# A change to a kernel

A Trainium2 kernel in raw Bass. Each change is traced through the code before it is run; then its result is given, and at the end why.

## The inputs

From the reference program:

~~~python
kernel_name = 'mk_rec_standalone_d1_rec_r8_469b24'
~~~

The reference program's inputs, by name, type and shape:

~~~text
r_dense: float32 [2048, 13]
r_sparse: int32 [2048, 26]
L0_rec_embed_tables: float32 [26, 12500, 32]
L0_rec_att_w_w: float32 [32, 8]
L0_rec_att_w_b: float32 [8]
L0_rec_att_d_w: float32 [8, 1]
L0_rec_att_d_b: float32 [1]
L0_rec_fin_w: float32 [45, 1]
L0_rec_fin_b: float32 [1]
~~~

## The kernel

This version passes the check below. Parts that the changes do not touch are left out, as marked.

~~~python
from contextlib import ExitStack
import concourse.bass as bass
from concourse import mybir
P = 128
G = 4
COL_TILES = 4
PAIRS_C = 4
PAIRS_G = COL_TILES * PAIRS_C
TILE = P // COL_TILES
GROUPS_B = 8
ROWS_G = P // GROUPS_B
PAIRS_B = GROUPS_B * PAIRS_G
RING = 4
HIDDEN = 6
BATCH = 4
ROWS_SP = 32
SP_FIELD = 24
TILES_SP = (1, 2, 2, 1)
PLACED = 2
SP_PLACE = 21
SP_FIRST = 13
LOOK = (3, 9, 15, 19)
CHUNKS = 7
CHUNK_ROWS = 14
PART_ROWS = CHUNKS * CHUNK_ROWS
CHUNK_DT = mybir.dt.float16
PARTS = 2
HALVES = (slice(0, 4), slice(4, 7))
TILE_FIELDS = (1, 2, 4, 5, 6, 8, 9, 10, 11, 13, 14, 16, 18, 20, 22)
TILE_FIELDS_LAST = tuple(range(1, 13))
ONEHOTS = 3
CHUNK_BLOCKS = 4
CHUNK_FIELDS = {0: 1, 1: 6, 2: 11, 3: 17}
ROW_FIELDS = {0: 2, 1: 8, 2: 13, 3: 19}
ROW_DT = mybir.dt.bfloat16
FAR = -2.0 ** 127
SPLIT_FIELD = {2: 4, 3: 8}
DMA_SCRATCH = 8192
DIRECT_LAST = 21
FINALS_HOME_FIELD, LATE_EXP_FIELD, LATE_SUMS_FIELD = 2, 3, 5
FIRST_FIELDS = 13
def layout(n_fields, n_dense):
    at, cols = 0, {}
    for name, width in (("offset", n_fields), ("w", TILE), ("fin", GROUPS_B * TILE), ("d", 2 * TILE), ("bias_a", 1),
                        ("bias_s", 1), ("dense_w", n_dense), ("fin_b", 1), ("ident", P),
                        ("look_chunk", CHUNKS), ("look_row", CHUNK_ROWS), ("row_here", 1)):
        cols[name] = slice(at, at + width)
        at += width
    return cols, at
def attention_fm(nc, dense, sparse, tables, params, look_index, sp_index, chunk_numbers, row_numbers, out):
    f32, i32, f32r = mybir.dt.float32, mybir.dt.int32, mybir.dt.float32r
    ALU, ACT, AX = mybir.AluOpType, mybir.ActivationFunctionType, mybir.AxisListType
    B, F = sparse.shape
    assert P * CHUNKS <= 2 ** 11
    V, D = tables.shape[1:]
    N_DENSE = dense.shape[1]
    T = B // P
    QUADS = T // G
    PAIRS = F * (F - 1) // 2
    GROUPS = -(-PAIRS // PAIRS_G)
    BANKS = -(-GROUPS // GROUPS_B)
    FULL = BANKS - 1
    LAST = PAIRS - (GROUPS - 1) * PAIRS_G
    LAST_C = -(-LAST // COL_TILES)
    EARLY_PAIRS = FULL * PAIRS_B
    END_GROUPS = GROUPS - FULL * GROUPS_B
    WIDTH = (GROUPS - 1) * PAIRS_G + LAST_C * COL_TILES
    COPIES = F - 1
    LOOKS = len(LOOK)
    assert P * PART_ROWS >= V and P * PART_ROWS - V <= V and LOOK[-1] < F - 1 and CHUNK_ROWS * D <= PAIRS_C * P
    TILES_Q = LOOKS * G
    TILES = QUADS * TILES_Q
    assert len(TILE_FIELDS) + 1 == TILES_Q and len(TILE_FIELDS_LAST) == TILES_Q - G and CHUNK_BLOCKS == LOOKS
    def place_of(tile):
        return tile // TILES_Q, tile % TILES_Q // G, tile % G
    def tiles_beside(q, f):
        if f == 0:
            return list(range(G)) if q == 0 else []
        at = G + q * TILES_Q
        fields = TILE_FIELDS + (F,) if q < QUADS - 1 else TILE_FIELDS_LAST
        return [at + k for k, beside in enumerate(fields) if beside == f and at + k < TILES]
    for q in range(QUADS):
        for f in range(1, F):
            for tile in tiles_beside(q, f):
                of, n, g = place_of(tile)
                assert f + 1 < LOOK[n] if of == q else of == q + 1 and LOOK[n] < f
    SHARED_LAST = next(f for f in range(F) if f * (f + 1) // 2 >= (GROUPS_B + 1) * PAIRS_G) - 3
    look_bank, shared_through = [], []
    for q in range(QUADS):
        for f in range(F + 1):
            for tile in tiles_beside(q, f):
                look_bank.append(1 if f <= SHARED_LAST and look_bank and look_bank[-1] == 0 else 0)
        shared_through.append(max(tile for tile in range(len(look_bank)) if look_bank[tile]) + 1)
    def taken_before(tile):
        return max([t + 1 for t in range(tile) if look_bank[t] == look_bank[tile]], default=0)
    def gathers_of(f):
        if f in LOOK:
            return 0
        return G - PLACED if f == SP_FIELD else G
    PLACED_COLS = slice((G - PLACED) * D, G * D)
    assert FIRST_FIELDS <= SP_FIRST < SP_PLACE < SP_FIELD and len(TILES_SP) == QUADS and max(TILES_SP) <= PLACED
    assert SP_FIELD not in LOOK
    assert G * D == P and B % (P * G) == 0 and RING < GROUPS and 1 < END_GROUPS
    pieces = []
    for f in range(F):
        a, end = f * (f - 1) // 2, f * (f + 1) // 2
        while a < end:
            b = min(end, (a // PAIRS_G + 1) * PAIRS_G)
            pieces.append((f, a, b))
            a = b
    PIECES = len(pieces)
    def pieces_before_field(f):
        return sum(1 for piece in pieces if piece[0] < f)
    def pieces_through_group(g):
        return sum(1 for piece in pieces if piece[1] < (g + 1) * PAIRS_G)
    def groups_of(f):
        first, end = f * (f - 1) // 2 // PAIRS_G, f * (f + 1) // 2 // PAIRS_G
        return list(range(first, GROUPS if f == F - 1 else end)) if f else []
    batch_ends = [gr for gr in range(GROUPS) if gr == GROUPS - 1 or
                  gr % BATCH == BATCH - 1 and gr < FULL * GROUPS_B or
                  gr == GROUPS - 4]
    assert groups_of(F - 1) == [GROUPS - 3, GROUPS - 2, GROUPS - 1] and groups_of(F - 2) == [GROUPS - 4]
    BATCHES = len(batch_ends)
    def batches_through_group(gr):
        return 1 + sum(1 for end in batch_ends if end < gr)
    def place(gr):
        return gr % BATCH * 2 + gr % GROUPS_B // BATCH
    EARLY_FIELD = 1 + next(f for f in range(F) if FULL * GROUPS_B in groups_of(f))
    assert EARLY_FIELD < F - 1
    def pairs_c(gr):
        return PAIRS_C if gr < GROUPS - 1 else LAST_C
    def turned_by_dve(q, f):
        return f == F - 1 or q == QUADS - 1 and f >= DIRECT_LAST
    copies = [(q, f) for q in range(QUADS) for f in range(1, F) if not turned_by_dve(q, f)]
    cols, _ = layout(F, N_DENSE)
    ctx = ExitStack()
    with ctx:
        def sb(name, shape, dt=f32):
            return ctx.enter_context(nc.sbuf_tensor(name, shape, dt))
        def psum(name, shape):
            return ctx.enter_context(nc.psum_tensor(name, shape, f32))
        def sem(name):
            return ctx.enter_context(nc.semaphore(name))
        par = sb("par", [P, params.shape[1]])
        ids = sb("ids", [P, T, F], i32)
        clamped = sb("clamped", [P, T, F])
        rows_first = sb("rows_first", [P, G, FIRST_FIELDS], i32)
        rows = sb("rows", [P, T, F], i32)
        emb = sb("emb", [P, F, G * D])
        emb_placed = sb("emb_placed", [P, QUADS, PLACED * D])
        sp_ids = sb("sp_ids", [T, P], i32)
        sp_rows = sb("sp_rows", [T, P], i32)
        look_parts = sb("look_parts", [P, LOOKS, CHUNKS, PARTS, CHUNK_ROWS * D], f32r)
        index = sb("index", [QUADS * LOOKS * G, P], i32)
        index_chunk = sb("index_chunk", [QUADS * LOOKS * G, P], CHUNK_DT)
        spread = sb("spread", [QUADS * LOOKS * G, G], CHUNK_DT)
        chunk_of = sb("chunk_of", [P, CHUNK_BLOCKS, G * P], CHUNK_DT)
        index_row = sb("index_row", [QUADS * LOOKS * G, P], ROW_DT)
        row_hot = sb("row_hot", [CHUNK_ROWS, CHUNK_BLOCKS, G * P], ROW_DT)
        far = sb("far", [CHUNK_ROWS, CHUNK_ROWS, D], ROW_DT)
        onehot = sb("onehot", [P, ONEHOTS, CHUNKS, P], f32r)
        emb_t = sb("emb_t", [P, COPIES, P])
        ring = sb("ring", [P, RING, PAIRS_C, COL_TILES, P])
        hidden = sb("hidden", [P, HIDDEN, PAIRS_C * P])
        shared = sb("shared", [P, 2 * PAIRS_C * P + 2 * G * WIDTH])
# ... lines 166 to 168 left out
        raw_group = {0: 2, 1: 0, 2: 2}
        raw = [ring[:, raw_group[n]:raw_group[n] + 2].rearrange("p r c j b -> p (r c j b)")[:, 0:PART_ROWS * D]
               if n in raw_group else shared[:, 0:PART_ROWS * D] for n in range(LOOKS)]
        raw = [cut.rearrange("p (c x) -> p c x", c=CHUNKS) for cut in raw]
        expd = score[:, :, 0:PAIRS]
        wrap, moved = (score[:].rearrange("p g e -> p (g e)")[:, i * T * F:(i + 1) * T * F].rearrange(
            "p (t f) -> p t f", f=F) for i in range(2))
        index_clamped, index_wrap, index_part = (
            final[0:QUADS * LOOKS * G].rearrange("p g e -> p (g e)")[:, G * P + i * P:G * P + (i + 1) * P] for i in range(3))
        sp_clamped, sp_wrap = (score[0:T].rearrange("p g e -> p (g e)")[:, i * P:(i + 1) * P] for i in range(2))
        neg_max = sb("neg_max", [P, G])
# ... lines 180 to 196 left out
        prob = sb("prob", [P, T])
        turned = [psum(f"turned{i}", [P, PAIRS_C, P]) for i in range(2)]
        first = [psum(f"first{i}", [P, PAIRS_C * P]) for i in range(2)]
        sums_s = psum("sums_s", [P, PAIRS_C * P])
        sums_f = psum("sums_f", [P, PAIRS_C * P])
        back = psum("back", [P, PAIRS_C, P])
        back_end = first[1][:].rearrange("p (c b) -> p c b", b=P)
        assert GROUPS % 2 == 1
        looked_own = psum("looked_own", [P, PAIRS_C * P])
        looked_rows = [bank[:, 0:CHUNK_ROWS * D] for bank in (looked_own[:], back[:].rearrange("p c b -> p (c b)"))]
        chunk_first = first[0][:, 0:G * P]
        raw_copy = [bank[:, 0:CHUNK_ROWS * D] for bank in (sums_s, first[1])]
        chunk_here = [turned[i][:, 2, 0:CHUNKS] for i in range(2)]
        ids_first_in = sem("ids_first_in")
        ids_in = sem("ids_in")
        offsets_in = sem("offsets_in")
        par_in = sem("par_in")
        feats_in = sem("feats_in")
        rows_steps = sem("rows_steps")
        rows_first_ready = sem("rows_first_ready")
        rows_ready = sem("rows_ready")
        sp_ids_in = sem("sp_ids_in")
        sp_steps = sem("sp_steps")
        sp_rows_ready = sem("sp_rows_ready")
        sp_gathered = [sem(f"sp_gathered{i}") for i in range(sum(TILES_SP))]
        placed_gathered = sem("placed_gathered")
        placed = sem("placed")
        gathered = [sem(f"gathered{f}") for f in range(F)]
        transposed = sem("transposed")
        turned_made = sem("turned_made")
        look_table_in = [sem(f"look_table_in{n}") for n in range(len(LOOK))]
        look_table_first_in = sem("look_table_first_in")
        look_raw_copied = sem("look_raw_copied")
        look_high_made = [sem(f"look_high_made{n}") for n in range(len(LOOK))]
        look_low_made = [sem(f"look_low_made{n}") for n in range(len(LOOK))]
        spread_made = sem("spread_made")
        chunk_first_spread = sem("chunk_first_spread")
        index_in = sem("index_in")
        index_steps = sem("index_steps")
        index_chunk_made = sem("index_chunk_made")
        chunk_numbers_home = sem("chunk_numbers_home")
        chunk_of_first_in = sem("chunk_of_first_in")
        chunk_of_in = [sem(f"chunk_of_in{i}") for i in range(CHUNK_BLOCKS)]
        chunk_here_made = sem("chunk_here_made")
        index_row_made = sem("index_row_made")
        row_numbers_home = sem("row_numbers_home")
        rows_of_first_in = sem("rows_of_first_in")
        rows_of_in = [sem(f"rows_of_in{i}") for i in range(CHUNK_BLOCKS)]
# ... lines 245 to 248 left out
        look_taken = sem("look_taken")
        pieces_done = sem("pieces_done")
        first_done = sem("first_done")
        relu_done = sem("relu_done")
        scores_done = sem("scores_done")
        finals_done = sem("finals_done")
        second_s_done = sem("second_s_done")
        second_f_done = sem("second_f_done")
# ... lines 257 to 281 left out
        def scores_in_bank(places):
            return back[:].rearrange("p c (e g j) -> p e g c j", g=G, j=COL_TILES)[:, places]
        def finals_in_bank(places, bank):
            return bank.rearrange("p c (j e g) -> p e g c j", e=GROUPS_B, g=G)[:, places]
        every = slice(0, GROUPS_B)
        end_whole = slice(0, GROUPS_B, 2)
        end_last = slice(place(GROUPS - 1), place(GROUPS - 1) + 1)
        assert END_GROUPS == BATCH + 1
        def pairs_of(tile, gr, n):
            cut = tile[:, :, gr * PAIRS_G:(gr + n) * PAIRS_G]
            return cut.rearrange("p g (e c j) -> p e g c j", c=PAIRS_C, j=COL_TILES)
        def chunk_numbers_of(block, n=1):
            rows = chunk_numbers[block:block + n].rearrange("k x -> (k x)").unsqueeze(0)
            return rows.broadcast_to((P, n * G * P))
        def row_numbers_of(block, n=1):
            rows = row_numbers[block:block + n].rearrange("k x -> (k x)").unsqueeze(0)
            return rows.broadcast_to((CHUNK_ROWS, n * G * P))
        def ends_early_bank(q, gr):
            return q == QUADS - 1 and gr == FULL * GROUPS_B - 1
        block = ctx.enter_context(nc.Block())
        @block.sync
        def _(sp):
            by_tile = sparse.rearrange("(p t) f -> p t f", t=T)
            sp.dma_start(ids[:, 0:G], by_tile[:, 0:G]).then_inc(ids_first_in, 16)
            sp.dma_start(ids[:, G:], by_tile[:, G:]).then_inc(ids_in, 16)
            sp.dma_start(index[:], look_index).then_inc(index_in, 16)
            sp.dma_start(sp_ids[:], sp_index).then_inc(sp_ids_in, 16)
            stacked = tables.rearrange("f v d -> (f v) d")
            def load_table(n):
                rows_n = stacked[LOOK[n] * V:LOOK[n] * V + P * PART_ROWS].rearrange(
                    "(p c i) d -> p c (i d)", p=P, c=CHUNKS)
                if n == 0:
                    sp.dma_start(raw[n][:, HALVES[0]], rows_n[:, HALVES[0]]).then_inc(look_table_first_in, 16)
                    sp.dma_start(raw[n][:, HALVES[1]], rows_n[:, HALVES[1]]).then_inc(look_table_in[n], 16)
                else:
                    sp.dma_start(raw[n], rows_n).then_inc(look_table_in[n], 16)
# ... lines 318 to 321 left out
            for q in range(QUADS):
                for i in range(PLACED - TILES_SP[q], PLACED):
                    t = q * G + G - PLACED + i
                    for p in range(0, P, ROWS_SP):
# ... lines 326 to 335 left out
                        for k in range(ROWS_SP):
                            sp.dma_start(emb_placed[p + k:p + k + 1, q, i * D:(i + 1) * D],
                                         stacked[bass.ds(at[k], 1), :]).then_inc(sp_gathered[tiles], 16)
                    tiles += 1
            sp.wait_ge(prob_done, 1)
# ... lines 341 to 343 left out
        def _(pool):
            stacked = tables.rearrange("f v d -> (f v) d")
            pool.wait_ge(rows_first_ready, 1)
            for q in range(QUADS):
                for f in range(F):
# ... lines 349 to 360 left out
                    for g in range(gathers_of(f)):
                        if q == 0 and f < FIRST_FIELDS:
                            row, at = rows_first[:, g, f:f + 1], f * V * D
                        else:
                            row, at = rows[:, q * G + g, f:f + 1], 0
                        pool.indirect_dma_start(
                            emb[:, f, g * D:(g + 1) * D], None, stacked, bass.IndirectOffsetOnAxis(ap=row, axis=0),
                            element_offset=at,
                        ).then_inc(gathered[f], 16)
        @block.tensor
        def _(pe):
# ... lines 372 to 378 left out
            for g in range(G):
                row = spread[:, g:g + 1].broadcast_to((QUADS * LOOKS * G, P))
                mm = nc.tensor.matmul(chunk_first[:, g * P:(g + 1) * P], row, index_chunk[:], start=True, stop=True)
            mm.then_inc(chunk_first_spread, 1)
            for q in range(QUADS):
                def look_up(tile):
# ... lines 385 to 390 left out
                    for k in range(PARTS):
                        for c in range(CHUNKS):
                            if of == 0 and g == 0 and k == 0 and c in (HALVES[0].start, HALVES[1].start):
                                pe.wait_ge(look_high_made[n], 1 if c == 0 else 2)
                            if of == 0 and g == 0 and k == 1:
                                pe.wait_ge(look_low_made[n], c + 1)
# ... lines 397 to 399 left out
                        pe.wait_ge(row_hot_made, of * LOOKS + n + 1)
                    if tile == 0:
                        pe.wait_ge(far_made, 1)
                    mm = nc.tensor.matmul(looked_rows[look_bank[tile]], row_hot[:, n, g * P:(g + 1) * P],
                                          far[:].rearrange("k i d -> k (i d)"), start=False, stop=True)
                    mm.then_inc(looked, 1)
                def beside(f):
                    for tile in tiles_beside(q, f):
                        look_up(tile)
                def first_products(gr):
                    pe.wait_ge(pieces_done, q * PIECES + pieces_through_group(gr))
                    if gr >= 2:
                        pe.wait_ge(relu_done, q * GROUPS + (gr - 1))
                    if gr == 1 and q:
                        pe.wait_ge(final_done, q * BANKS)
                    n = pairs_c(gr)
                    for j in range(COL_TILES):
                        mm = nc.tensor.matmul(first[gr % 2][j * TILE:(j + 1) * TILE, 0:n * P], w,
                                              ring[:, gr % RING, 0:n, j, :], start=True, stop=True)
                    mm.then_inc(first_done, 1)
                def final_products(gr):
                    n, e = gr // GROUPS_B, gr % GROUPS_B
                    if e == 0 and n:
                        pe.wait_ge(second_f_done, q * FULL + n)
                    row = fin[:, place(gr), :]
                    for j in range(COL_TILES):
                        mm = nc.tensor.matmul(sums_f[j * TILE:(j + 1) * TILE, 0:pairs_c(gr) * P], row,
                                              ring[:, gr % RING, 0:pairs_c(gr), j, :], start=e == 0,
                                              stop=e == GROUPS_B - 1 or gr >= GROUPS - 2, skip_group_check=True)
                    mm.then_inc(finals_done, 1)
                def score_products(batch):
                    first_gr, end = batch_ends[batch - 1] + 1 if batch else 0, batch_ends[batch]
                    n = first_gr // GROUPS_B
                    pe.wait_ge(relu_done, q * GROUPS + (end + 1))
                    if first_gr % GROUPS_B == 0 and n:
                        pe.wait_ge(second_s_done, q * BANKS + n)
                    for gr in range(first_gr, end + 1):
                        tile, half = place(gr) // 2, place(gr) % 2
                        cut = slice(0, pairs_c(gr) * P)
                        mm = nc.tensor.matmul(sums_s[tile * TILE:(tile + 1) * TILE, cut], d_sel[:, half, :],
                                              hidden[:, gr % HIDDEN, cut], start=half == 0,
                                              stop=half == 1 or gr >= FULL * GROUPS_B, skip_group_check=True)
                    mm.then_inc(scores_done, 1)
                def finals_back(n):
                    if n < FULL:
                        pe.wait_ge(second_f_done, q * FULL + (n + 1))
                        if n:
                            pe.wait_ge(score_done, q * FULL + n)
                        else:
                            pe.wait_ge(look_taken, shared_through[q])
                    else:
                        pe.wait_ge(second_f_end_done, q + 1)
                    home = back if n < FULL else back_end
                    for c in range(PAIRS_C):
                        mm = nc.tensor.transpose(home[:, c, :], second_f[:, c * P:(c + 1) * P], ident)
                    mm.then_inc(back_f_done, 1)
                def scores_back(n):
                    pe.wait_ge(second_s_done, q * BANKS + (n + 1))
                    if n < FULL:
                        pe.wait_ge(final_done, q * BANKS + (n + 1))
                    for c in range(PAIRS_C):
                        mm = nc.tensor.transpose(back[:, c, :], second_s[:, c * P:(c + 1) * P], ident)
                    mm.then_inc(back_s_done, 1)
                beside(0)
                for f in range(1, F - 1):
                    done = groups_of(f)
                    for gr in done:
                        if gr == done[-1]:
                            beside(f)
                        first_products(gr)
                        turns = gr and gr % GROUPS_B == 0 and not ends_early_bank(q, gr - 1)
                        if turns:
                            finals_back(gr // GROUPS_B - 1)
                        if gr - 1 in batch_ends and not ends_early_bank(q, gr - 1):
                            score_products(batch_ends.index(gr - 1))
                        final_products(gr)
                        if turns:
                            scores_back(gr // GROUPS_B - 1)
                        if ends_early_bank(q, gr):
                            score_products(batch_ends.index(gr))
                            finals_back(FULL - 1)
                            scores_back(FULL - 1)
                    if not done:
                        beside(f)
                score_products(BATCHES - 2)
                first_products(GROUPS - 3)
                final_products(GROUPS - 3)
                first_products(GROUPS - 2)
                first_products(GROUPS - 1)
                final_products(GROUPS - 2)
                score_products(BATCHES - 1)
                final_products(GROUPS - 1)
# ... lines 492 to 495 left out
        def _(act):
# ... lines 497 to 506 left out
            def make_high(n, part):
                act.wait_ge(look_table_first_in if n == 0 and part == 0 else look_table_in[n], 16)
                nc.scalar.activation(look_parts[:, n, HALVES[part], 0, :], raw[n][:, HALVES[part]], ACT.Copy
                                     ).then_inc(look_high_made[n], 1)
            def copy_raw(n):
                for c in range(CHUNKS):
                    copy = n * CHUNKS + c
                    if copy >= 2:
                        act.wait_ge(look_low_made[(copy - 2) // CHUNKS], (copy - 2) % CHUNKS + 1)
                    nc.scalar.activation(raw_copy[copy % 2], raw[n][:, c], ACT.Copy).then_inc(look_raw_copied, 1)
            make_high(0, 0)
            make_high(0, 1)
# ... lines 519 to 529 left out
            for q in range(QUADS):
                def relu_group(gr):
                    act.wait_ge(first_done, q * GROUPS + (gr + 1))
                    if gr >= HIDDEN:
                        act.wait_ge(scores_done, q * BATCHES + batches_through_group(gr - HIDDEN))
                    cut = slice(0, pairs_c(gr) * P)
                    nc.scalar.activation(hidden[:, gr % HIDDEN, cut], first[gr % 2][:, cut], ACT.Relu,
                                         bias=par[:, cols["bias_a"]]).then_inc(relu_done, 1)
                def copy_finals(n):
                    act.wait_ge(finals_done, q * GROUPS + (n + 1) * GROUPS_B)
                    if n:
                        act.wait_ge(back_f_done, q * BANKS + n)
                    nc.scalar.activation(second_f[:], sums_f[:], ACT.Copy).then_inc(second_f_done, 1)
                def copy_scores(n):
                    act.wait_ge(scores_done, q * BATCHES + batches_through_group(min((n + 1) * GROUPS_B, GROUPS) - 1))
                    if n:
                        act.wait_ge(back_s_done, q * BANKS + n)
                    nc.scalar.activation(second_s[:], sums_s[:], ACT.Identity,
                                         bias=par[:, cols["bias_s"]]).then_inc(second_s_done, 1)
                def exponentiate_late(of):
                    act.wait_ge(max_done, of + 1)
                    for g in range(G):
                        nc.scalar.activation(expd[:, g, EARLY_PAIRS:], score[:, g, EARLY_PAIRS:PAIRS], ACT.Exp,
                                             bias=neg_max[:, g:g + 1],
                                             accum_out=late[:, 0, g:g + 1]).then_inc(late_exp_done, 1)
                        if g == 1:
                            act.wait_ge(rise_done, of + 1)
                            nc.scalar.activation(fade[:], rise[:], ACT.Exp).then_inc(fade_done, 1)
                def finals_home(n, of=q):
                    act.wait_ge(back_f_done, of * BANKS + (n + 1))
                    whole = GROUPS_B if n < FULL else END_GROUPS - 1
                    mv = nc.scalar.activation(pairs_of(final, n * GROUPS_B, whole),
                                              finals_in_bank(every, back[:]) if n < FULL else finals_in_bank(end_whole, back_end), ACT.Copy)
                    if n == FULL:
                        end = final[:, :, (GROUPS - 1) * PAIRS_G:].rearrange("p g (c j) -> p g c j", j=COL_TILES)
                        mv = nc.scalar.activation(end, finals_in_bank(end_last, back_end)[:, 0, :, 0:LAST_C, :], ACT.Copy)
                    mv.then_inc(final_done, 1)
                def scores_home(n):
                    act.wait_ge(back_s_done, q * BANKS + (n + 1))
                    nc.scalar.activation(pairs_of(score, n * GROUPS_B, GROUPS_B), scores_in_bank(every),
                                         ACT.Copy).then_inc(score_done, 1)
                def exponentiate_early():
                    act.wait_ge(early_max_done, q + 1)
                    for g in range(G):
                        nc.scalar.activation(expd[:, g, 0:EARLY_PAIRS], score[:, g, 0:EARLY_PAIRS], ACT.Exp,
                                             bias=neg_max_early[:, g:g + 1],
                                             accum_out=early[:, 0, g:g + 1]).then_inc(early_exp_done, 1)
                def place_rows():
                    act.wait_ge(placed_gathered, (QUADS * PLACED - sum(TILES_SP)) * 16)
                    for i in range(sum(TILES_SP[:q]), sum(TILES_SP[:q + 1])):
                        act.wait_ge(sp_gathered[i], P * 16)
                    nc.scalar.activation(emb[:, SP_FIELD, PLACED_COLS], emb_placed[:, q, :], ACT.Copy
                                         ).then_inc(placed, 1)
                def load_chunks(n):
                    block = (q + 1) * LOOKS + n
                    if block < QUADS * LOOKS:
                        act.wait_ge(onehot_made, (block - LOOKS + 1) * G)
                        act.dma_start(chunk_of[:, n], chunk_numbers_of(block)).then_inc(chunk_of_in[n], 16)
                def load_rows(n):
                    block = (q + 1) * LOOKS + n
                    if block < QUADS * LOOKS:
                        act.wait_ge(looked, (block - LOOKS + 1) * G)
                        act.dma_start(row_hot[:, n], row_numbers_of(block)).then_inc(rows_of_in[n], 16)
                def copy_turned(f):
                    if (q, f) in copies:
                        act.wait_ge(transposed, q * F + (f + 1))
                        if q or f > 1:
                            act.wait_ge(pieces_done, q * PIECES + pieces_before_field(2 if f == 2 else f - 1))
                        nc.scalar.activation(turned[f % 2][:, 0, :], emb_t[:, f, :], ACT.Copy).then_inc(turned_made, 1)
                copy_turned(1)
                for f in range(1, F):
                    if f == SP_PLACE:
                        place_rows()
                    copy_turned(f + 1)
                    if q and f == FINALS_HOME_FIELD:
                        finals_home(FULL, q - 1)
                    if q and f == LATE_EXP_FIELD:
                        exponentiate_late(q - 1)
                    for n in range(LOOKS):
                        if f == CHUNK_FIELDS[n]:
                            load_chunks(n)
                        if f == ROW_FIELDS[n]:
                            load_rows(n)
                    if q == 0:
                        for n in range(2, LOOKS):
                            for part in range(len(HALVES)):
                                if f == SPLIT_FIELD[n] - 1:
                                    make_high(n, part)
                            if f == SPLIT_FIELD[n] - 1:
                                copy_raw(n)
                    done = groups_of(f)
                    for gr in done:
# ... lines 622 to 624 left out
                        if gr % GROUPS_B == GROUPS_B - 1:
                            copy_finals(gr // GROUPS_B)
                        if gr and gr % GROUPS_B == 0 and not ends_early_bank(q, gr - 1):
                            finals_home(gr // GROUPS_B - 1)
                            copy_scores(gr // GROUPS_B - 1)
# ... lines 630 to 634 left out
                copy_scores(FULL)
                if q < QUADS - 1:
                    act.wait_ge(finals_done, (q + 1) * GROUPS)
                    act.wait_ge(back_f_done, q * BANKS + FULL)
                    nc.scalar.activation(second_f[:], sums_f[:], ACT.Copy).then_inc(second_f_end_done, 1)
                else:
                    finals_home(FULL)
                    exponentiate_late(q)
# ... lines 643 to 645 left out
        def _(dve):
# ... lines 647 to 655 left out
            dve.wait_ge(par_in, 16)
            nc.vector.tensor_copy(spread[:], par[0:QUADS * LOOKS * G, cols["ident"]][:, 0:G]).then_inc(spread_made, 1)
            dve.wait_ge(index_in, 16)
            nc.vector.tensor_scalar(index_clamped[:], index[:], float(-V), float(V - 1), ALU.max, ALU.min
                                    ).then_inc(index_steps, 1)
            dve.wait_ge(index_steps, 1)
# ... lines 662 to 684 left out
            def make_onehot(tile, f):
                of, n, g = place_of(tile)
                if g == 0 and tile:
                    make_row_hot(of, n)
                numbers, here = chunk_of[:, n, g * P:(g + 1) * P], chunk_here[f % 2]
                if of == 0 and n == 0:
                    dve.wait_ge(chunk_first_spread, 1)
                    numbers, here = chunk_first[:, g * P:(g + 1) * P], par[:, cols["look_chunk"]]
                elif of == 0:
                    dve.wait_ge(chunk_of_first_in, 16)
                else:
                    dve.wait_ge(chunk_of_in[n], of * 16)
                if tile >= ONEHOTS:
                    dve.wait_ge(looked, tile - ONEHOTS + 1)
                shape = (P, CHUNKS, P)
                nc.vector.tensor_tensor(onehot[:, tile % ONEHOTS], numbers.unsqueeze(1).broadcast_to(shape),
                                        here.unsqueeze(2).broadcast_to(shape), ALU.is_equal).then_inc(onehot_made, 1)
            def make_row_hot(of, n):
                if of == 0:
                    dve.wait_ge(rows_of_first_in, 16)
                else:
                    dve.wait_ge(rows_of_in[n], of * 16)
                nc.vector.tensor_scalar(row_hot[:, n], row_hot[:, n], par[0:CHUNK_ROWS, cols["row_here"]], None,
                                        ALU.is_equal).then_inc(row_hot_made, 1)
            def make_low(n, part):
                dve.wait_ge(look_high_made[n], part + 1)
                for c in range(HALVES[part].start, HALVES[part].stop):
                    copy = n * CHUNKS + c
                    dve.wait_ge(look_raw_copied, copy + 1)
                    nc.vector.tensor_tensor(look_parts[:, n, c, 1, :], raw_copy[copy % 2],
                                            look_parts[:, n, c, 0, :], ALU.subtract).then_inc(look_low_made[n], 1)
# ... lines 716 to 735 left out
            for here in chunk_here:
                nc.vector.tensor_copy(here, par[:, cols["look_chunk"]]).then_inc(chunk_here_made, 1)
            dve.wait_ge(chunk_here_made, 2)
            dve.wait_ge(feats_in, 16)
            dense_w = par[:, cols["dense_w"]].unsqueeze(1).broadcast_to((P, T, N_DENSE))
            nc.vector.tensor_tensor(feats_w[:], feats[:], dense_w, ALU.mult).then_inc(linear_steps, 1)
            dve.wait_ge(linear_steps, 1)
            nc.vector.tensor_reduce(linear[:], feats_w[:], AX.X, ALU.add).then_inc(linear_steps, 1)
            dve.wait_ge(linear_steps, 2)
            nc.vector.tensor_scalar(linear_b[:], linear[:], par[:, cols["fin_b"]], None, ALU.add).then_inc(linear_steps, 1)
            for q in range(QUADS):
                def turn_field(f):
                    if f in LOOK:
                        dve.wait_ge(look_taken, q * TILES_Q + (LOOK.index(f) + 1) * G)
                    if gathers_of(f):
                        dve.wait_ge(gathered[f], (q + 1) * (16 * gathers_of(f)))
                    if f == SP_FIELD:
                        dve.wait_ge(placed, q + 1)
                    if turned_by_dve(q, f):
                        dve.wait_ge(pieces_done, q * PIECES + pieces_before_field(f - 1))
                        tr = nc.vector.transpose(turned[f % 2][:, 0, :], emb[:, f, :])
                    if f < COPIES:
                        tr = nc.vector.transpose(emb_t[:, f, :], emb[:, f, :])
                    tr.then_inc(transposed, 1)
                def take_looked(tile):
                    of, n, g = place_of(tile)
                    dve.wait_ge(looked, tile + 1)
                    nc.vector.tensor_reduce(emb[:, LOOK[n], g * D:(g + 1) * D],
                                            looked_rows[look_bank[tile]].rearrange("p (i d) -> p d i", d=D), AX.X, ALU.max
                                            ).then_inc(look_taken, 1)
                def pair_products(f, a, b):
                    gr, at = a // PAIRS_G, a % PAIRS_G
                    i = a - f * (f - 1) // 2
                    n = b - a
                    if q == 0 and at == 0 and gr in raw_group.values():
                        dve.wait_ge(look_low_made[max(n for n in raw_group if raw_group[n] == gr)], CHUNKS)
                    if at == 0 and gr >= RING:
                        dve.wait_ge(finals_done, q * GROUPS + (gr - RING + 1))
                    slot = ring[:, gr % RING].rearrange("p c j b -> p (c j) b")
                    nc.vector.tensor_tensor(slot[:, at:at + n, :], emb_t[:, i:i + n, :],
                                            turned[f % 2][:, 0, :].unsqueeze(1).broadcast_to((P, n, P)),
                                            ALU.mult).then_inc(pieces_done, 1)
                def late_maximum(of):
                    dve.wait_ge(back_s_done, (of + 1) * BANKS)
                    nc.vector.tensor_copy(pairs_of(score, FULL * GROUPS_B, END_GROUPS - 1),
                                          scores_in_bank(end_whole))
                    end = score[:, :, (GROUPS - 1) * PAIRS_G:].rearrange("p g (c j) -> p g c j", j=COL_TILES)
                    nc.vector.tensor_copy(end, scores_in_bank(end_last)[:, 0, :, 0:LAST_C, :]
                                          ).then_inc(score_end_done, 1)
                    dve.wait_ge(score_end_done, of + 1)
                    nc.vector.tensor_reduce(neg_max_late[:], score[:, :, EARLY_PAIRS:PAIRS], AX.X, ALU.max,
                                            negate=True).then_inc(late_max_done, 1)
                    dve.wait_ge(late_max_done, of + 1)
                    nc.vector.tensor_tensor(neg_max[:], neg_max_early[:], neg_max_late[:], ALU.min).then_inc(max_done, 1)
                    dve.wait_ge(max_done, of + 1)
                    nc.vector.tensor_tensor(rise[:], neg_max[:], neg_max_early[:], ALU.subtract).then_inc(rise_done, 1)
                def late_sums(of):
# ... lines 793 to 808 left out
                    nc.vector.reciprocal(inv[:], total[:, 0]).then_inc(inv_done, 1)
                    dve.wait_ge(late_num_done, (of + 1) * G)
                    nc.vector.tensor_tensor(total[:, 1], faded[:, 1], late[:, 1], ALU.add).then_inc(total_done, 1)
                    dve.wait_ge(total_done, (of + 1) * 2)
                    dve.wait_ge(inv_done, of + 1)
                    nc.vector.tensor_tensor(pooled[:, of * G:(of + 1) * G], total[:, 1], inv[:], ALU.mult).then_inc(pooled_done, 1)
                end_tile = G + (q + 1) * TILES_Q
                if q == 0:
                    for tile in tiles_beside(q, 0)[:-1]:
                        take_looked(tile)
                        if tile == 0:
                            for part in range(len(HALVES)):
                                make_low(1, part)
                        if tile < 2:
                            make_onehot(3 + tile, 0)
                if q:
                    dve.wait_ge(pieces_done, q * PIECES)
                turn_field(0)
                turn_field(1)
                for f in range(F):
                    if q == 0:
                        for n in range(2, LOOKS):
                            for part in range(len(HALVES)):
                                if f == SPLIT_FIELD[n]:
                                    make_low(n, part)
                    if f and turned_by_dve(q, f):
                        turn_field(f)
                        dve.wait_ge(transposed, q * F + (f + 1))
                    elif f:
                        dve.wait_ge(turned_made, copies.index((q, f)) + 1)
                    if 0 < f < F - 1 and not turned_by_dve(q, f + 1):
                        turn_field(f + 1)
                    for tile in tiles_beside(q, f) if f else []:
                        if tile + 1 < TILES:
                            make_onehot(tile + 1, f)
                    for field, a, b in pieces:
                        if field == f:
                            pair_products(f, a, b)
                    before = []
                    if f == 1:
                        before = tiles_beside(q, 0)[-1:] if q == 0 else tiles_beside(q - 1, F)
                    elif f:
                        before = tiles_beside(q, f - 1)
                    if q and f == 1:
                        late_maximum(q - 1)
                    for tile in before:
                        take_looked(tile)
                    if q and f == LATE_SUMS_FIELD:
                        late_sums(q - 1)
                    if f == EARLY_FIELD:
                        dve.wait_ge(score_done, (q + 1) * FULL)
                        nc.vector.tensor_reduce(neg_max_early[:], score[:, :, 0:EARLY_PAIRS], AX.X, ALU.max,
                                                negate=True).then_inc(early_max_done, 1)
                dve.wait_ge(final_done, q * BANKS + FULL)
                for g in range(G):
                    dve.wait_ge(early_exp_done, q * G + (g + 1))
                    nc.vector.tensor_tensor_reduce(
                        out=expd[:, g, 0:EARLY_PAIRS], in0=expd[:, g, 0:EARLY_PAIRS],
                        in1=final[:, g, 0:EARLY_PAIRS], scale=1.0, scalar=0.0, op0=ALU.mult, op1=ALU.add,
                        accum_out=early[:, 1, g:g + 1]).then_inc(early_num_done, 1)
                if q < QUADS - 1:
                    make_onehot(end_tile, 0)
                else:
                    dve.wait_ge(finals_done, (q + 1) * GROUPS)
                    dve.wait_ge(back_f_done, q * BANKS + FULL)
                    nc.vector.tensor_copy(second_f[:], sums_f[:]).then_inc(second_f_end_done, 1)
                    late_maximum(q)
                    late_sums(q)
            dve.wait_ge(pooled_done, QUADS)
            dve.wait_ge(linear_steps, 3)
            nc.vector.tensor_tensor(logit[:], pooled[:], linear_b[:], ALU.add).then_inc(logit_done, 1)
# ... lines 880 to 883 left out
def lay_out_params(att_w, att_b, att_d, att_d_b, fin_w, fin_b, n_fields, vocab):
    import numpy as np
    D, H = att_w.shape
# ... lines 887 to 913 left out
def kernel(r_dense, r_sparse, L0_rec_embed_tables, L0_rec_att_w_w, L0_rec_att_w_b, L0_rec_att_d_w,
# ... lines 915 to 933 left out
    args = [nc.dram_tensor(name, a.shape, mybir.dt.from_np(a.dtype), kind="ExternalInput").ap()
            for name, a in arrays.items()]
    chunk_numbers = nc.dram_tensor("chunk_numbers", (arrays["dense"].shape[0] // (P * G) * len(LOOK), G * P),
                                   CHUNK_DT, kind="Internal").ap()
    row_numbers = nc.dram_tensor("row_numbers", (arrays["dense"].shape[0] // (P * G) * len(LOOK), G * P),
                                 ROW_DT, kind="Internal").ap()
    out = nc.dram_tensor("out", (arrays["dense"].shape[0],), mybir.dt.float32, kind="ExternalOutput").ap()
# ... lines 941 to 943 left out
~~~

## The check

Each version is built for the chip and then run in the instruction-level simulator with its race detector on. The run must end, and the outputs must be finite and agree with the reference within bounds. A version can fail by a data race, a semaphore race, a deadlock, NaN or inf, wrong values, a read of memory that it has not written, or a refusal by the build. The simulator fills memory that was never written with NaN and refuses most reads of bytes that still belong to an earlier tile. The race detector takes semaphore waits and drains, with what follows from them, as order. Queue order serves between TensorE's matmuls and transposes, except in the row-tile case below; on another engine it does not order a compute instruction's write after an earlier compute instruction's read, whatever the distance. It also counts as data races, when nothing orders them, two engines on one PSUM bank and 32-partition quadrant, reads included; two matmuls from different row tiles of one tiling mode into one bank and quadrant; and two Pool instructions in which different Q7 cores both read or both write the same 16 partitions, the cores being counted from each operand's start partition. A wait on an engine's compute instruction covers its earlier compute instructions. Most reads of SBUF or PSUM bytes last written under another tensor's name are refused, padding included.

## Change 1, to the kernel above

~~~diff
--- before.py
+++ after.py
@@ -36,7 +36,6 @@
 FAR = -2.0 ** 127
 SPLIT_FIELD = {2: 4, 3: 8}
 DMA_SCRATCH = 8192
-DIRECT_LAST = 21
 FINALS_HOME_FIELD, LATE_EXP_FIELD, LATE_SUMS_FIELD = 2, 3, 5
 FIRST_FIELDS = 13
 def layout(n_fields, n_dense):
@@ -129,9 +128,6 @@
     assert EARLY_FIELD < F - 1
     def pairs_c(gr):
         return PAIRS_C if gr < GROUPS - 1 else LAST_C
-    def turned_by_dve(q, f):
-        return f == F - 1 or q == QUADS - 1 and f >= DIRECT_LAST
-    copies = [(q, f) for q in range(QUADS) for f in range(1, F) if not turned_by_dve(q, f)]
     cols, _ = layout(F, N_DENSE)
     ctx = ExitStack()
     with ctx:
@@ -223,7 +219,6 @@
         placed = sem("placed")
         gathered = [sem(f"gathered{f}") for f in range(F)]
         transposed = sem("transposed")
-        turned_made = sem("turned_made")
         look_table_in = [sem(f"look_table_in{n}") for n in range(len(LOOK))]
         look_table_first_in = sem("look_table_first_in")
         look_raw_copied = sem("look_raw_copied")
@@ -590,17 +585,9 @@
                     if block < QUADS * LOOKS:
                         act.wait_ge(looked, (block - LOOKS + 1) * G)
                         act.dma_start(row_hot[:, n], row_numbers_of(block)).then_inc(rows_of_in[n], 16)
-                def copy_turned(f):
-                    if (q, f) in copies:
-                        act.wait_ge(transposed, q * F + (f + 1))
-                        if q or f > 1:
-                            act.wait_ge(pieces_done, q * PIECES + pieces_before_field(2 if f == 2 else f - 1))
-                        nc.scalar.activation(turned[f % 2][:, 0, :], emb_t[:, f, :], ACT.Copy).then_inc(turned_made, 1)
-                copy_turned(1)
                 for f in range(1, F):
                     if f == SP_PLACE:
                         place_rows()
-                    copy_turned(f + 1)
                     if q and f == FINALS_HOME_FIELD:
                         finals_home(FULL, q - 1)
                     if q and f == LATE_EXP_FIELD:
@@ -751,7 +738,7 @@
                         dve.wait_ge(gathered[f], (q + 1) * (16 * gathers_of(f)))
                     if f == SP_FIELD:
                         dve.wait_ge(placed, q + 1)
-                    if turned_by_dve(q, f):
+                    if f:
                         dve.wait_ge(pieces_done, q * PIECES + pieces_before_field(f - 1))
                         tr = nc.vector.transpose(turned[f % 2][:, 0, :], emb[:, f, :])
                     if f < COPIES:
@@ -824,20 +811,15 @@
                 if q:
                     dve.wait_ge(pieces_done, q * PIECES)
                 turn_field(0)
-                turn_field(1)
                 for f in range(F):
                     if q == 0:
                         for n in range(2, LOOKS):
                             for part in range(len(HALVES)):
                                 if f == SPLIT_FIELD[n]:
                                     make_low(n, part)
-                    if f and turned_by_dve(q, f):
+                    if f:
                         turn_field(f)
                         dve.wait_ge(transposed, q * F + (f + 1))
-                    elif f:
-                        dve.wait_ge(turned_made, copies.index((q, f)) + 1)
-                    if 0 < f < F - 1 and not turned_by_dve(q, f + 1):
-                        turn_field(f + 1)
                     for tile in tiles_beside(q, f) if f else []:
                         if tile + 1 < TILES:
                             make_onehot(tile + 1, f)
~~~

### Trace

1. The diff in order.
 - The constant `DIRECT_LAST`, the function `turned_by_dve` and the list `copies` go.
 - The semaphore `turned_made` goes.
 - On ScalarE, `copy_turned` goes, with its writes of `turned[f % 2][:, 0, :]`, its reads of `emb_t`, and its waits on `transposed` and `pieces_done`.
 - In `turn_field`, the condition becomes `if f:`, so VectorE writes both `turned[f % 2][:, 0, :]` and `emb_t[:, f, :]`.
 - In the VectorE loop, `turn_field(1)` before the loop and the early `turn_field(f + 1)` go. Each f ≥ 1 runs `turn_field(f)` and then waits `transposed` at `q * F + (f + 1)`.

2. Is the new operand legal? `nc.vector.transpose(turned[f % 2][:, 0, :], emb[:, f, :])` reads 128 fp32 columns of SBUF and writes fp32 to PSUM. The Trainium skill's PSUM page lets VectorE write PSUM with 4-byte dtypes. Both tiles start at partition 0. `turned[i]` is [128, 4, 128] fp32, 2048 bytes, one bank. The values are the same block transpose that `emb_t` gets, which the removed path copied. Numbers do not change.

3. Semaphore arithmetic on `transposed`. Take F = 26, an assumed size consistent with `LOOK`, `SP_FIELD` 24 and the group assertions. Each `turn_field` does one `tr.then_inc(transposed, 1)` on its last transpose. For f = 0 only `emb_t[:, 0]` is written: count q*26+1. For f = 1 both are written and the second increments: q*26+2, which the wait names. For f = 12 the count is q*26+13. For f = 25, `f < COPIES` is false, so the single PSUM transpose increments: q*26+26. Each quad gives exactly F. The first transpose of a pair has no increment, but a wait on the later one covers it. Only VectorE increments the semaphore, in queue order, so no wait can be met by another engine's increment.

4. Read after write in `pair_products`. At f = 1 it reads `emb_t[:, 0]` and `turned[1]`; both precede the wait on q*F+2. At f = 12 it reads `emb_t` 0..11 and `turned[0]`, covered by count q*F+13. At f = F-1 it reads up to `emb_t[:, F-2]`, written in the preceding trip. Nothing read is still unwritten, although the turns now come one trip later.

5. Can the transpose overwrite `turned` while an earlier product reads it? `dve.wait_ge(pieces_done, q * PIECES + pieces_before_field(f - 1))` covers fields up to f-2, which last used that buffer. For f = 1 and f = 2 the extra count is 0, since field 0 has no pieces. At q = 0 there is no earlier reader of column 0; at q ≥ 1 the base `q * PIECES` covers all of the last quad. All these pieces were issued earlier on VectorE, so the wait can be met. This closes the double buffer.

6. Can `emb_t[:, f]` be overwritten early? Its old readers are last quad's products, covered by `if q: dve.wait_ge(pieces_done, q * PIECES)`. This quad's products for smaller fields read only columns below f. ScalarE no longer reads `emb_t`, so no cross-engine hazard is left.

7. Bank sharing. `chunk_here` sits in `turned[i][:, 2, 0:CHUNKS]`, written and read by VectorE. The new writes touch column block 0, disjoint bytes. The removed ScalarE writes were the only printed accesses to these banks by another engine, so bank conflicts shrink.

8. Lookup fields. `turn_field(3)` waits `look_taken` at q*16+4. At q = 0, three tiles are taken before the loop and the fourth in trip f = 1, so trip 3 can pass. At q ≥ 1 the last tile beside F is taken in trip 1. For field 9, in the quads before the last, tiles beside 1, 2, 4, 5 are taken by trip 6. For field 19, in those quads, the last is beside 16, taken in trip 17. Later turns only loosen this. Does next quad's take of `emb[:, 3]` come before this quad's turn is done? The first such tile is beside 18, taken in trip 19, after the direct wait on `transposed` for field 3. Closed.

9. Did ScalarE lean on the removed waits? `place_rows` writes `emb[:, SP_FIELD, PLACED_COLS]` with no `transposed` wait of its own. At q ≥ 1 it runs at f = 21. Before that, `relu_group` waited `first_done` of quad q, whose matmul waited `pieces_done` past `q * PIECES`, which VectorE issued after last quad's turn of field 24. That closes the write-after-read.

10. Startup banks: `copy_raw(3)` on ScalarE at f = 7 writes `sums_s` and `first[1]`. Group 1 (pairs 16..31) is complete at f = 8, and VectorE's `make_low(3, …)` in trip 8 waits `look_raw_copied` before those pieces. TensorE's `first_products(1)` waits the pieces, so ScalarE being free to run earlier or later does no harm. `copy_raw(2)` at f = 3 is likewise paced by `look_low_made`.

11. ScalarE later: `finals_home(FULL, q - 1)` rewrites the end of `final`, last read by `late_sums(q-2)` in quad q-1 trip 5. Relu waits of quad q-1 on later pieces cover it. `exponentiate_late` waits `max_done` and `rise_done`. `scores_home` and `finals_home` in a quad wait TensorE results that depend on that quad's pieces, hence on the early sums of the previous quad.

12. Did VectorE lean on `turned_made`? `neg_max_early` is rewritten after `score_done` of (q+1)*FULL, later on ScalarE than the old exponentials. `late_maximum` follows a previous `late_sums`, whose printed part waits on `late_num_done`; its exp and fade waits are left out. ScalarE's later `score_done` and `early_exp_done` increments also cover `exponentiate_late(q-1)` before `late_maximum(q)`.

13. Any cycle? VectorE trip 4 needs ScalarE f = 3; trip 8 needs f = 7. ScalarE's `load_chunks(1)` at f = 6 needs 8 onehots, reached in trip 4; `load_rows(1)` at f = 8 needs 8 lookups, reached beside 5. `turn_field(24)` needs `placed` from f = 21, which, besides the gathers it waits for, needs pieces only of fields up to 20. No cycle appears. The waits at the head of `look_up` and in Pool's loop are left out; nothing can be said of them except that the `transposed` counts they could use keep their meaning.

14. Forecast: no fault found. The riskiest new access is the VectorE transpose into `turned[f % 2]` on every field, closed by the `pieces_done` wait before it and the `transposed` wait after it. The change mostly removes overlap between engines and should cost time only. The version is expected to pass.

Verdict before the run: it passes the check (chance of passing: 91 in 100).

### Result

The version failed with a data race.

~~~text
RaceCondition: Single-core race (core 0)
WRITE(ring) without proper synchronization with prior op READ(ring) which is PE instruction #491, but this WRITE is only synchronized with PE instructions through #461.
Prior Instruction I-7207 :  PE Matmult out=[dt.float32@sums_f_set:[[512, 32], [1, 256]]] in=[dt.float32@ring_set:[[8192, 128], [512, 2], [1, 128]], dt.float32@par_set+90:[[544, 128], [1, 32]]] start_tensor_calc=False stop_tensor_calc=True tile_size=(128, 32) tile_position=(0, 0) 
Current Instruction I-9802 : DVE TensorTensor out=[dt.float32@ring_set:[[8192, 128], [1, 128]]] in=[dt.float32@emb_t_set:[[3200, 128], [1, 128]], dt.float32@turned1_set:[[512, 128], [1, 128]]] op=AluOpType.mult  update:S[pieces_done]++1
~~~

## Trying a fix

A DVE product writes a ring slot that PE #491 still reads; DVE is ordered only through PE #461. The read has two 128-column blocks and goes to `sums_f`: it is `final_products(GROUPS - 1)`. With F = 26, GROUPS is 21, so group 20 uses slot 20 % 4 = 0. The write reads one `emb_t` column and `turned1`: field 1's product, group 0 of the next quad, again slot 0. `pair_products` waits `finals_done` only for `gr >= RING`. The deleted `turned_made` wait supplied the rest: ScalarE made that copy after its `finals_done` wait at `(q + 1) * GROUPS`. `pieces_done` says nothing of PE reads. Groups 0 to 3 of each later quad need all previous finals, count `q * GROUPS`; slots 1 to 3 last held groups 17 to 19. The ring's own guard is the place, since it serves all four slots.

~~~diff
--- before.py
+++ after.py
@@ -757,6 +757,6 @@
                     if q == 0 and at == 0 and gr in raw_group.values():
                         dve.wait_ge(look_low_made[max(n for n in raw_group if raw_group[n] == gr)], CHUNKS)
-                    if at == 0 and gr >= RING:
-                        dve.wait_ge(finals_done, q * GROUPS + (gr - RING + 1))
+                    if at == 0 and (q or gr >= RING):
+                        dve.wait_ge(finals_done, q * GROUPS + max(0, gr - RING + 1))
                     slot = ring[:, gr % RING].rearrange("p c j b -> p (c j) b")
                     nc.vector.tensor_tensor(slot[:, at:at + n, :], emb_t[:, i:i + n, :],
~~~

Group 0 of a later quad now waits for all 21 finals of each earlier quad, and first products precede their finals on PE, so both kinds of ring read are covered. Later groups keep their counts. The previous quad's finals need only pieces already issued and ScalarE's relus, so no cycle is expected; the deleted path implied the same wait. The remaining risk is another order that `turned_made` carried into the left-out lines. Chance of passing: 88 in 100.

The patched version passed the check.

The run confirms the patch on the check, though not on a chip. It cures the fault and keeps the whole change. "Groups 0 to 3 of each later quad need all previous finals" is false: groups 1 to 3 need the last quad's counts 18, 19 and 20; group 0's wait covers them. "Later groups keep their counts" holds only from group 4 on: groups 1 to 3 of a later quad had no such wait and now repeat group 0's. "Need only pieces already issued and ScalarE's relus" is false: `final_products` also waits `second_f_done`.

## Why change 1 failed

The rule is the check's: queue order does not span engines, so a write after another engine's read needs a wait that leads back to that read. Until the change, ScalarE's own queue carried it, from the end of one quad to `copy_turned(1)` of the next, and `turned_made` passed it to VectorE. A chip could be harmed too, since the Trainium skill's architecture page calls unsynced concurrent access to the same memory a real hazard.

The trace in hindsight. Step 12 asked the right question, whether VectorE leaned on `turned_made`, but tested only the score, exponential and late-sum buffers. No step checked `ring` for overwriting: steps 4 to 6 examined the inputs of the products and not their output slot.

The guard `gr >= RING` was printed, and putting q = 1, gr = 0 into it would have shown that it gives no wait. Step 6's `dve.wait_ge(pieces_done, q * PIECES)` proves that VectorE's own products are done, not that TensorE has read the last of them. Following `turned_made` back through ScalarE's queue would have shown what the deleted wait carried.

Step 14 then ranked the `turned` write as the riskiest access, and called the change mostly a loss of overlap. The counts in steps 3 and 13 hold on recount, and so do those in step 8 for the quads before the last.

To carry over. When a change removes a cross-engine wait, list every earlier wait on the signalling engine that it carried, and check each reused buffer at the outer-loop boundary, especially where the buffer's own guard uses an index that restarts each trip.
